# A change to a kernel

A Trainium2 kernel in raw Bass. Each change is traced through the code before it is run; then its result is given, and at the end why.

## The inputs

From the reference program:

~~~python
kernel_name = 'mk_gnn_ffn_d2_gnn_r8_30ad30'
~~~

The reference program's inputs, by name, type and shape:

~~~text
x: float32 [6250, 256]
src: int32 [100000]
dst: int32 [100000]
L0_gnn_W: float32 [256, 256]
L0_gnn_a_l: float32 [1, 4, 64]
L0_gnn_a_r: float32 [1, 4, 64]
L0_ffn_Wr: float32 [256, 8]
L0_ffn_br: float32 [8]
L0_ffn_W1: float32 [8, 256, 512]
L0_ffn_b1: float32 [8, 512]
L0_ffn_W2: float32 [8, 512, 256]
L0_ffn_b2: float32 [8, 256]
L0_ffn_gamma: float32 [256]
L0_ffn_beta: float32 [256]
L1_gnn_W1: float32 [512, 256]
L1_gnn_g1: float32 [512]
L1_gnn_b1: float32 [512]
L1_gnn_W2: float32 [256, 512]
L1_gnn_g2: float32 [256]
L1_gnn_b2: float32 [256]
L1_ffn_gate_w: float32 [256, 8]
L1_ffn_gate_b: float32 [8]
L1_ffn_w1: float32 [8, 256, 1024]
L1_ffn_b1: float32 [8, 1024]
L1_ffn_w2: float32 [8, 1024, 256]
L1_ffn_b2: float32 [8, 256]
~~~

## The kernel

This version passes the check below. Parts that the changes do not touch are left out, as marked.

~~~python
from contextlib import ExitStack
import concourse.bass as bass
from concourse import mybir
ALU = mybir.AluOpType
ACT = mybir.ActivationFunctionType
AX = mybir.AxisListType
F32 = mybir.dt.float32
F16 = mybir.dt.float16
BF16 = mybir.dt.bfloat16
I32 = mybir.dt.int32
P = 128
N = 6250
D = 256
TILES = 49
NP = TILES * P
# ... lines 16 to 18 left out
E = 100000
EP, EC = P, 782
SHORT = E - (EP - 1) * EC
PADDED = EC - SHORT
ET = 880
PAIR_BITS = 8
PAIR = 1 << PAIR_BITS
PAIRS = ET // 2
TD = 832
HALF = ET // 2
QUAD = 4
QUADS = 4
RING = QUADS * QUAD
# ... lines 32 to 37 stand in the diff
LOW = -1.0e38
FAR = -float(1 << 100)
OCT = 8
OCTS = ET // OCT
ODD = OCT // 2
ROWS = 4
TW = D + 4 + 6
RW = TW + 8
CODES = 16
KEYS = 12 + CODES
LOCALS = (ET + P - 1) // P
# ... lines 49 to 67 left out
def setup(nc, c, ctx):
    sb = lambda name, shape, dt: ctx.enter_context(nc.sbuf_tensor(name, shape, dt))
    c.iota = sb("iota", [P, ET], F32)
    c.iota16 = sb("iota16", [P, ET], F16)
    c.pidx = sb("pidx", [P, 1], F32)
    c.ident = sb("ident", [P, P], F32)
    c.ident16 = sb("ident16", [P, P], BF16)
    c.ones = sb("ones", [P, P], F32)
    c.below = sb("below", [P, P], F32)
    c.upto = sb("upto", [P, P], F32)
    c.zeros = sb("zeros", [P, EC], F32)
# ... lines 79 to 82 left out
    with nc.Block() as block:
        @block.gpsimd
        def _(pool):
# ... lines 86 to 92 left out
            nc.gpsimd.memset(c.ones[:, :], 1.0).then_inc(made, 1)
            nc.gpsimd.memset(c.zeros[:, :], 0.0).then_inc(made, 1)
# ... lines 95 to 123 left out
def stepped(eng, stages, total, u):
    whole = total // u * u
# ... lines 126 to 137 left out
def sort_edges(nc, c, x, src, dst):
    c.phase = "sort"
    sem = lambda name: nc_sem(nc, c, name)
    trio = c.trio
    place_ready, onehot, paid, spread, placed, unpacked = (
        sem(s) for s in "place_ready onehot paid spread placed unpacked".split())
    cleared, emptied_table, positioned, copied, passed, padded, beyond = (
        sem(s) for s in "cleared emptied_table positioned copied passed padded beyond".split())
    local_ready, turned, evicted, local_stored = (
        sem(s) for s in "local_ready turned evicted local_stored".split())
# ... lines 148 to 157 stand in the diff
    with ExitStack() as ctx:
        sb = lambda name, shape, dt: ctx.enter_context(nc.sbuf_tensor(f"sort_{name}", shape, dt))
        ps = lambda name, shape: ctx.enter_context(nc.psum_tensor(f"sort_{name}", shape, F32))
        keys = {t: sb(f"key_{t}", [EP, EC], I32) for t in ("src", "dst")}
# ... lines 162 to 185 stand in the diff
        ps_pos = ps("pos", [P, 2, 512])
        block = ctx.enter_context(nc.Block())
        halves = lambda t: t.rearrange("p (a b) -> p a b", a=2)
        @block.sync
        def _(sp):
            sp.wait_ge(padded, 4)
            for t, (key, other) in (("dst", (dst, src)), ("src", (src, dst))):
                for to, of in ((keys[t], key), (others[t], other)):
                    sp.dma_start(to[0:EP - 1, :], of[0:(EP - 1) * EC].rearrange("(p c) -> p c", p=EP - 1)
                                 ).then_inc(loaded[t], 16)
                    sp.dma_start(to[EP - 1:EP, 0:SHORT], of[(EP - 1) * EC:E].rearrange("(p c) -> p c", p=1)
                                 ).then_inc(loaded[t], 16)
            sp.dma_start(c.x0[0:N, :], x[:, :]).then_inc(filled, 16)
            sp.dma_start(c.x0[N:NP, :], c.zeros[0:PADS, 0:D]).then_inc(filled, 16)
            sp.dma_start(c.slots_in[0:X1 * SLOTS, :].rearrange("(p r) d -> p r d", p=P),
                         c.zeros[:, 0:D].unsqueeze(1).broadcast_to([P, X1 * SLOTS // P, D])).then_inc(filled, 16)
            sp.wait_ge(cleared, 1)
            sp.dma_start(c.slots_dst[0:P * TD, :].rearrange("(p t) w -> p t w", p=P), back[:, :, :]
                         ).then_inc(emptied_table, 16)
            sp.wait_ge(evicted, 1)
            sp.dma_start(c.codes[:, :], codes[:, :, :].rearrange("p t f -> p (t f)")).then_inc(local_stored, 16)
            sp.wait_ge(evicted, 4)
            sp.dma_start(c.locals[0:(LOCALS - 1) * P, :].rearrange("(k t) p -> t k p", t=P),
                         local[:, 0:(LOCALS - 1) * P].rearrange("t (k p) -> t k p", p=P)).then_inc(local_stored, 16)
            sp.dma_start(c.locals[(LOCALS - 1) * P:ET, :], local[0:LAST_LOCAL, (LOCALS - 1) * P:LOCALS * P]
                         ).then_inc(local_stored, 16)
            sp.wait_ge(local_stored, 48)
            sp.wait_ge(filled, 48)
# ... lines 214 to 220 stand in the diff
            pool.wait_ge(positioned, 3)
            def batch(i, s):
                pool.sem_inc(passed, 1)
                pool.tensor_copy(few[:, s, :, :].rearrange("p b w -> p w b"),
                                 trio[:, :, bass.ds((4 * i + s) * B, B)]).then_inc(copied, 1)
                pool.wait_ge(copied, 4 * i + s + 1)
                pool.sem_inc(passed, 1)
                for k in range(B):
# ... lines 229 to 233 left out
            with pool.Fori(1, FIRST // 4) as i:
                for s in range(4):
                    pool.wait_ge(sent[s], i * (16 * B))
                    batch(i, s)
            for s in range(FIRST % 4):
                pool.wait_ge(sent[s], (FIRST // 4) * (16 * B))
                batch(FIRST // 4, s)
            for s in range(4):
# ... lines 242 to 260 stand in the diff
                step(dve.tensor_copy(dst_lo[:, :], key[:, :]))
                step(dve.tensor_copy(trio[:, 1, :], oth[:, :]))
                dve.tensor_scalar(trio[:, 2, :], key[:, :], 1.0, None, ALU.add).then_inc(positioned, 1)
            else:
                step(dve.tensor_copy(plo[:, :], key[:, :]))
# ... lines 266 to 283 stand in the diff
            step(dve.tensor_copy(nt[:, :], small_i[:, 1, :]))
# ... lines 285 to 291 stand in the diff
            dve.wait_ge(ended[t], 1)
            step(dve.tensor_copy(endc[:, :], pss[0:TILES, 192:193]))
            dve.tensor_scalar(ge[:, 0:many], c.iota[0:TILES, 0:many], endc[:, 0:1], None, ALU.is_ge).then_inc(based[t], 1)
# ... lines 295 to 331 stand in the diff
            dve.memset(out_of[:, :], 0.0).then_inc(beyond, 1)
            dve.tensor_scalar(edge[:, :], c.pidx[:, :], float(EP - 1), None, ALU.is_equal).then_inc(beyond, 1)
            dve.wait_ge(beyond, 2)
            dve.tensor_scalar(out_of[:, HC - PADDED:HC], c.iota[:, 0:PADDED], float(P), float(ET * P + P - 1), ALU.mult,
# ... lines 336 to 343 stand in the diff
                                  ).then_inc(place_ready, 1)
                dve.tensor_scalar(hot[:, k, :], c.iota16[0:EP, :], ptile[:, bass.ds(t, 1)], None, ALU.is_equal)
                dve.tensor_scalar(dlo[:, k, :], c.iota16[0:EP, 0:P], dst_lo[:, bass.ds(t, 1)], None, ALU.is_equal)
                dve.tensor_scalar(dhi[:, k, :], c.iota16[0:EP, 0:TILES], dst_hi[:, bass.ds(t, 1)], None,
                                  ALU.is_equal).then_inc(onehot, 1)
            stepped(dve, [(0, factors)], EC, U)
            n = [0]
            def step(ins):
                ins.then_inc(unpacked, 1)
                n[0] += 1
                dve.wait_ge(unpacked, n[0])
# ... lines 355 to 366 left out
            for at, many, shift, low in fields:
                step(dve.tensor_scalar(u3[:, :], u2[:, :], shift, low, ALU.arith_shift_right, ALU.bitwise_and))
                step(dve.tensor_copy(field[:, :], u3[:, :]))
                step(dve.tensor_tensor(codes[:, :, at:at + many], field[:, :].unsqueeze(2).broadcast_to([P, ET, many]),
                                       c.iota[:, 0:many].unsqueeze(1).broadcast_to([P, ET, many]), ALU.is_equal))
            dve.sem_inc(evicted, 1)
            dve.wait_ge(turned, 1)
            full = (LOCALS - 5) * P
            dve.tensor_copy(local[:, 0:4 * P], ps_pos[:, 0, :]).then_inc(evicted, 1)
            dve.tensor_copy(local[:, 4 * P:4 * P + full], ps_pos[:, 1, 0:full]).then_inc(evicted, 1)
            dve.tensor_copy(local[0:LAST_LOCAL, 4 * P + full:LOCALS * P], ps_pos[0:LAST_LOCAL, 1, full:full + P]
                            ).then_inc(evicted, 1)
# ... lines 379 to 384 stand in the diff
                nc.scalar.activation(l12[:, k, 0, :], lo1[:, k, :], ACT.Copy, scale=pay1[:, bass.ds(t, 1)])
# ... lines 386 to 429 stand in the diff
                for a in range(2):
                    pe.matmul(acc[:, a, 0:HALF], c.zeros16[:, 0:P], c.zeros16[:, :], start=True, stop=False)
            pe.matmul(psd[:, 0:TILES], c.zeros16[:, 0:P], c.zeros16[:, 0:TILES], start=True, stop=False)
            def place(t, k, turn):
                pe.wait_ge(onehot, t + 1)
                pe.wait_ge(paid, t + 1)
                for m, acc in enumerate(accs):
                    for a in range(2):
# ... lines 438 to 448 left out
            for k in range(LOCALS):
                n = min(P, ET - k * P)
                at = (k % 4) * P
                last = pe.transpose(ps_pos[0:n, k // 4, at:at + P], c.loc_s[:, k * P:k * P + n], c.ident[:, :])
            last.then_inc(turned, 1)
def normalise(dve, sem, rooted, g, x, out, st, mean, rstd, var, done=0):
    tmp = var
    n = [0]
    def step(ins):
        ins.then_inc(sem, 1)
        n[0] += 1
        dve.wait_ge(sem, done + n[0])
    for k in range(UNROLL):
        last = dve.bn_stats(st[:, k, :], x[:, k, :])
# ... lines 463 to 473 left out
        last = dve.tensor_scalar(out[:, k, :], x[:, k, :], mean[:, k:k + 1], rstd[:, k:k + 1], ALU.subtract,
                                 ALU.mult)
# ... lines 476 to 478 left out
def root(pool, c, sem, rooted, passed, g, rstd, var, done=0):
# ... lines 480 to 487 left out
    def step(ins):
        ins.then_inc(tabled, 1)
        n[0] += 1
        dve.wait_ge(tabled, n[0])
# ... lines 492 to 503 left out
    for k, (at, many, shift, low) in enumerate(((12, 4, 5, 3), (16, 4, 3, 3), (20, 8, 0, 7))):
# ... lines 505 to 521 left out
def project_heads(nc, c, W, a_l, a_r):
    c.phase = "heads"
    sem = lambda name: nc_sem(nc, c, name)
    wloaded, rooted, lnstep, normed, turned, xt_made, projected, evac, passed, pieced, cut, tabled = (
        sem(s) for s in "wloaded rooted lnstep normed turned xt_made projected evac passed pieced cut tabled".split())
    xin, stored = [sem("xin0"), sem("xin1")], [sem("stored0"), sem("stored1")]
    with ExitStack() as ctx:
        sb = lambda name, shape, dt: ctx.enter_context(nc.sbuf_tensor(f"heads_{name}", shape, dt))
        ps = lambda name, shape: ctx.enter_context(nc.psum_tensor(f"heads_ps_{name}", shape, F32))
# ... lines 531 to 539 left out
        whole, five = sb("whole", [P, 2, P], I32), sb("five", [P, OCTS, 5], F32)
# ... lines 541 to 555 left out
        def _(dve):
            n = [0]
            def step(ins):
                ins.then_inc(lnstep, 1)
                n[0] += 1
                dve.wait_ge(lnstep, n[0])
# ... lines 562 to 564 left out
            for k in range(2):
                for j in range(2):
                    step(dve.tensor_tensor(prod[:, :], w[:, k, 0:D], al[:, j, :], ALU.mult))
                    at = D + 4 * (1 - j)
# ... lines 569 to 571 left out
            def pieces(g, s):
                dve.wait_ge(evac, g * UNROLL + UNROLL + 2)
                own, parts = ht[:, s, :, D:D + HEADS], ht[:, s, :, D + HEADS:TW].bitcast(BF16)
                at = 6 * g
                if isinstance(g, int) and g == GROUPS - 1:
# ... lines 577 to 579 left out
                    dve.wait_ge(cut, at + 1)
                    dve.tensor_tensor(last, last, bad[:, 0, :], ALU.add).then_inc(cut, 1)
                    dve.wait_ge(cut, at + 2)
                else:
                    dve.sem_inc(cut, 2)
                dve.tensor_copy(parts[:, :, 0:4], own).then_inc(cut, 1)
                dve.wait_ge(cut, at + 3)
                dve.tensor_tensor(rest[:, :, :], own, parts[:, :, 0:4], ALU.subtract).then_inc(cut, 1)
                dve.wait_ge(cut, at + 4)
                dve.tensor_copy(parts[:, :, 4:8], rest[:, :, :]).then_inc(cut, 1)
                dve.wait_ge(cut, at + 5)
                dve.tensor_tensor(parts[:, :, 8:12], rest[:, :, :], parts[:, :, 4:8], ALU.subtract).then_inc(cut, 1)
                dve.wait_ge(cut, at + 6)
# ... lines 593 to 653 left out
def gather_rows(pool, few, table, ring, gathered, freed, copied, passed, total=ET):
# ... lines 655 to 672 left out
def attend(nc, c):
    c.phase = "attend"
    W = HD + 1
    sem = lambda name: nc_sem(nc, c, name)
    (copied, passed, turned, evicted, spread, reduced, chain, chained, scaled, located, looked, scoring, scored,
     exped, weighed, oh_made, scattered, added, fallen, rescaled, tables, tabled) = (
        sem(s) for s in ("copied passed turned evicted spread reduced chain chained scaled located looked "
                         "scoring scored exped weighed oh_made scattered added fallen rescaled tables tabled").split())
# ... lines 681 to 684 left out
    with ExitStack() as ctx:
        sb = lambda name, shape, dt: ctx.enter_context(nc.sbuf_tensor(f"attend_{name}", shape, dt))
        ps = lambda name, shape, dt=F32: ctx.enter_context(nc.psum_tensor(f"attend_ps_{name}", shape, dt))
# ... lines 688 to 690 left out
        keys = sb("keys", [P, 2, OCT * P], BF16)
# ... lines 692 to 702 left out
        ps_key = ps("key", [P, OCT * P], BF16)
# ... lines 704 to 708 left out
        def _(sp):
            sp.sem_inc(located, 2)
            def codes(o, k, turn):
# ... lines 712 to 722 left out
        def _(pool):
            pool.memset(keys[:, :, :], 0.0).then_inc(emptied, 1)
# ... lines 725 to 795 left out
        def _(act):
# ... lines 797 to 802 left out
            def evict(o, k, turn):
                act.wait_ge(turned, o + 1 + ROWS)
                act.wait_ge(spread, o * ODD + ODD)
                nc.scalar.copy(keys[0:KEYS, k % 2, :], ps_key[0:KEYS, :]).then_inc(evicted, 1)
# ... lines 807 to 814 left out
            def weigh(lo, hi):
                def body(o, k, turn):
                    for m in range(lo, hi):
                        for h in range(HEADS):
                            last = nc.scalar.activation(wr[:, k % 2, m, h, 0:HD],
                                                        row[:, OCT * k + m, h * HD:(h + 1) * HD], ACT.Copy,
                                                        scale=wr[:, k % 2, m, h, HD:W])
# ... lines 822 to 828 left out
        def _(dve):
# ... lines 830 to 879 left out
            def score(o, k, turn):
# ... lines 881 to 889 left out
                dve.tensor_tensor(sc[:, k % 2, 2], sc[:, k % 2, 1], seen[:, :, 4:8], ALU.subtract).then_inc(scored, 1)
# ... lines 891 to 899 left out
            def rescale(o, k, turn):
                dve.wait_ge(fallen, o + 1)
                dve.wait_ge(added, o * ODD + 2)
                at = place[0].rearrange("p (h w) -> p h w", w=W)
                dve.tensor_tensor(at, at, fall[:, k, 1, :].unsqueeze(2).broadcast_to([P, HEADS, W]), ALU.mult
                                  ).then_inc(rescaled, 1)
            def add(o, k, j):
                at = place[j]
                if j == 0:
                    dve.wait_ge(rescaled, o + 1)
                dve.wait_ge(scattered, o * ODD + j + 2 * ODD + 1)
                dve.wait_ge(added, o * ODD + j + 2)
                dve.tensor_tensor(at, at, ps_sum[:, j % 2, 0:HEADS * W], ALU.add).then_inc(added, 1)
# ... lines 913 to 918 left out
def close_attention(nc, c):
    c.phase = "close"
    W = D + 4
    sem = lambda name: nc_sem(nc, c, name)
    rooted, lnstep, summed, normed, used, passed, counted, allsummed = (
        sem(s) for s in "rooted lnstep summed normed used passed counted allsummed".split())
    xin, stored = [sem("xin0"), sem("xin1")], [sem("stored0"), sem("stored1")]
    with ExitStack() as ctx:
        sb = lambda name, shape, dt: ctx.enter_context(nc.sbuf_tensor(f"close_{name}", shape, dt))
# ... lines 928 to 993 left out
def choose_experts(nc, c, Wr, br):
    c.phase = "choose"
    sem = lambda name: nc_sem(nc, c, name)
    loaded, step, given, expd = (sem(s) for s in "loaded step given expd".split())
    with ExitStack() as ctx:
        sb = lambda name, shape, dt: ctx.enter_context(nc.sbuf_tensor(f"choose_{name}", shape, dt))
# ... lines 1000 to 1002 left out
        one, two = sb("one", [P, 8], F32), sb("two", [P, 8], F32)
# ... lines 1004 to 1063 left out
def experts0(nc, c, W1, b1, W2, b2, gamma, beta):
# ... lines 1065 to 1067 left out
    sem = lambda name: nc_sem(nc, c, name)
    (wloaded, wready, rooted, lnstep, turned, xt_made, hidden, gelued, mixed, emptied, passed, step, out, copied) = (
        sem(s) for s in ("wloaded wready rooted lnstep turned xt_made hidden gelued mixed emptied passed step "
                         "out copied").split())
    xin, stored = [sem("xin0"), sem("xin1")], [sem("stored0"), sem("stored1")]
    sent = [sem(f"sent{k}") for k in range(2)]
    with ExitStack() as ctx:
        sb = lambda name, shape, dt: ctx.enter_context(nc.sbuf_tensor(f"experts0_{name}", shape, dt))
        ps = lambda name, shape: ctx.enter_context(nc.psum_tensor(f"experts0_ps_{name}", shape, F32))
# ... lines 1077 to 1187 left out
        def _(dve):
# ... lines 1189 to 1204 left out
            def body(g, s, j):
                dve.wait_ge(xin[s], 32 * j + 32)
                at = base + g * (UNROLL + 4)
# ... lines 1208 to 1226 left out
    sem = lambda name: nc_sem(nc, c, name)
    rooted, lnstep, normed, passed, step, powd, returned, unpacked = (
        sem(s) for s in "rooted lnstep normed passed step powd returned unpacked".split())
    xin, stored = [sem("xin0"), sem("xin1")], [sem("stored0"), sem("stored1")]
    with ExitStack() as ctx:
        sb = lambda name, shape, dt: ctx.enter_context(nc.sbuf_tensor(f"prep_{name}", shape, dt))
# ... lines 1233 to 1287 left out
def aggregate(nc, c, tag, table):
    c.phase = tag
    sem = lambda name: nc_sem(nc, c, name)
    copied, passed, oh_made, scattered, added = (sem(s) for s in "copied passed oh_made scattered added".split())
    gathered = [sem(f"gathered{k}") for k in range(QUADS)]
    with ExitStack() as ctx:
        few = ctx.enter_context(nc.sbuf_tensor(f"{tag}_few", [P, QUADS, QUAD], I32))
        sent = ctx.enter_context(nc.sbuf_tensor(f"{tag}_sent", [P, RING, D], F32))
        oh = ctx.enter_context(nc.sbuf_tensor(f"{tag}_oh", [P, RING, P], F32))
# ... lines 1297 to 1323 left out
            def add(q, k, turn_):
                for m in range(QUAD):
                    tile = q * QUAD + m
                    b = dve.value_load(c.buc_d[0:1, bass.ds(tile, 1)], min_val=0, max_val=TILES - 1)
                    dve.wait_ge(scattered, tile + RING + 1)
                    dve.wait_ge(added, tile + 8)
                    here = c.acc[:, bass.ds(b * D, D)]
                    dve.tensor_tensor(here, here, ps_sum[:, QUAD * (k % 2) + m, 0:D], ALU.add).then_inc(added, 1)
            skewed(dve, [(0, hots), (1, add)], TD // QUAD, QUADS)
            dve.wait_ge(added, TD + 8)
def conv_hidden(nc, c, W1t, g1, b1, W2t):
# ... lines 1335 to 1339 left out
    sem = lambda name: nc_sem(nc, c, name)
    (wloaded, scaled, turned, xt_made, hidden, statted, kept, passed, step, rooted, relued, sent, emptied, out) = (
        sem(s) for s in ("wloaded scaled turned xt_made hidden statted kept passed step rooted relued sent emptied "
                         "out").split())
    stored = [sem("stored0"), sem("stored1")]
    with ExitStack() as ctx:
        sb = lambda name, shape, dt: ctx.enter_context(nc.sbuf_tensor(f"conv_{name}", shape, dt))
        ps = lambda name, shape: ctx.enter_context(nc.psum_tensor(f"conv_ps_{name}", shape, F32))
# ... lines 1348 to 1425 left out
        def _(dve):
# ... lines 1427 to 1441 left out
            def body(g, s, j):
                for k in range(UNROLL):
                    if k == 0:
                        dve.wait_ge(stored[0], 16 * g + 16)
                    at = base + g * (UNROLL + 1)
# ... lines 1447 to 1491 left out
def close_conv(nc, c, g2, b2, gate_w, gate_b):
    c.phase = "closeconv"
    sem = lambda name: nc_sem(nc, c, name)
# ... lines 1495 to 1498 left out
    with ExitStack() as ctx:
        sb = lambda name, shape, dt: ctx.enter_context(nc.sbuf_tensor(f"closeconv_{name}", shape, dt))
        ps = lambda name, shape: ctx.enter_context(nc.psum_tensor(f"closeconv_ps_{name}", shape, F32))
# ... lines 1502 to 1507 left out
        with nc.Block() as block:
# ... lines 1509 to 1520 left out
                def add(g, s, j):
                    pe.wait_ge(scaled, g + 1)
                    for k in range(UNROLL):
                        pe.matmul(ps_m[:, 0:D], c.ones[:, :], c.acc[:, bass.ds((g * UNROLL + k) * D, D)], start=False,
                                  stop=False)
# ... lines 1526 to 1543 left out
            def _(dve):
# ... lines 1545 to 1551 left out
                def scale(g, s, j):
# ... lines 1553 to 1596 left out
        def _(dve):
# ... lines 1598 to 1600 left out
            def body(g, s, j):
                at = base + 4 * g
# ... lines 1603 to 1659 left out
def route(nc, c):
    c.phase = "route"
    sem = lambda name: nc_sem(nc, c, name)
    step, given, peed = (sem(s) for s in "step given peed".split())
    T8 = TILES * X1
    with ExitStack() as ctx:
        sb = lambda name, shape, dt: ctx.enter_context(nc.sbuf_tensor(f"route_{name}", shape, dt))
        p, e, oh, inc, tot, before, tmp = (sb(n, [P, T8], F32) for n in "p e oh inc tot before tmp".split())
        mx, sm, pm, idx, pos, kept, to, node = (sb(n, [P, TILES], F32) for n in "mx sm pm idx pos kept to node".split())
# ... lines 1669 to 1733 left out
    sem = lambda name: nc_sem(nc, c, name)
# ... lines 1735 to 1737 left out
        sb = lambda name, shape, dt: ctx.enter_context(nc.sbuf_tensor(f"dispatch_{name}", shape, dt))
# ... lines 1739 to 1769 left out
def experts1(nc, c, w1, b1, w2, b2):
# ... lines 1771 to 1774 left out
    sem = lambda name: nc_sem(nc, c, name)
    (turned, xt_made, hidden, relued, mixed, emptied, wfree, yfree, passed) = (
        sem(s) for s in "turned xt_made hidden relued mixed emptied wfree yfree passed".split())
    loaded, stored = [sem("loaded0"), sem("loaded1")], [sem("stored0"), sem("stored1")]
    with ExitStack() as ctx:
        sb = lambda name, shape, dt: ctx.enter_context(nc.sbuf_tensor(f"experts1_{name}", shape, dt))
        ps = lambda name, shape: ctx.enter_context(nc.psum_tensor(f"experts1_ps_{name}", shape, F32))
# ... lines 1782 to 1794 left out
        def _(sp):
            def load(e, s, j):
                sp.wait_ge(wfree, e + 1)
                one = bass.ds(e, 1)
# ... lines 1799 to 1881 left out
def combine(nc, c, out):
    c.phase = "combine"
    BIG = 3.4028234663852886e38
    sem = lambda name: nc_sem(nc, c, name)
    copied, passed, summed, step, gated = (sem(s) for s in "copied passed summed step gated".split())
    xin, got, stored = ([sem(f"{n}0"), sem(f"{n}1")] for n in ("xin", "got", "stored"))
    with ExitStack() as ctx:
        sb = lambda name, shape, dt: ctx.enter_context(nc.sbuf_tensor(f"combine_{name}", shape, dt))
        x, y, z, o = (sb(n, [P, 2, UNROLL * D], F32) for n in "xyzo")
        fill = sb("fill", [P, 3, UNROLL * D], F32)
        mask = sb("mask", [P, 2, 3, UNROLL * D], I32)
# ... lines 1893 to 1939 left out
        def _(act):
            act.sem_inc(stored[0], 16)
            act.sem_inc(stored[1], 16)
            def weigh(g, s, j):
                act.wait_ge(got[s], 16 * UNROLL * j + 16 * UNROLL)
                act.wait_ge(summed, g + 1)
                for k in range(UNROLL):
                    last = nc.scalar.activation(tiles(z, s)[:, k], tiles(y, s)[:, k], ACT.Copy,
                                                scale=c.gate[:, bass.ds(g * UNROLL + k, 1)])
                last.then_inc(gated, 1)
            def store(g, s):
                act.wait_ge(summed, g + 3)
                if isinstance(g, int):
                    at = g * UNROLL * P
# ... lines 1954 to 1969 left out
def build(nc, a, out):
    c = Ctx()
    with ExitStack() as ctx:
# ... lines 1973 to 1975 left out
        sb = lambda name, shape, dt: ctx.enter_context(nc.sbuf_tensor(name, shape, dt))
# ... lines 1977 to 1979 left out
        c.codes = dram("codes", [P, ET * CODES], BF16)
# ... lines 1981 to 1984 left out
        c.buc_d = sb("buc_d", [1, TD], I32)
# ... lines 1986 to 1989 left out
        with ExitStack() as early:
            c.trio = early.enter_context(nc.sbuf_tensor("trio", [EP, 3, EC], I32))
# ... lines 1992 to 2046 left out
~~~

## The check

Each version is built for the chip and then run in the instruction-level simulator with its race detector on. The run must end, and the outputs must be finite and agree with the reference within bounds. A version can fail by a data race, a semaphore race, a deadlock, NaN or inf, wrong values, a read of memory that it has not written, or a refusal by the build. The simulator fills memory that was never written with NaN and refuses most reads of bytes that still belong to an earlier tile.

## Change 1, to the kernel above

~~~diff
--- before.py
+++ after.py
@@ -32,6 +32,9 @@
 DONE = 16 * QUAD
 BATCH = 17
 LATER = 2 * GROUPS
+BOTH = (TILES + 1) // 2
+MIDDLE = 14
+LOW_BITS, ONE, SECOND = 11, 4, 4096
 FIRST = EC // BATCH - LATER
 HEADS, HD = 4, 64
 ZROW = NP - 1
@@ -148,10 +151,14 @@
     filled = sem("filled")
     sent = [sem(f"sent{s}") for s in range(4)]
     loaded = {"dst": sem("loaded_dst"), "src": sem("loaded_src")}
-    split, counted, summed, based, ended, table, masked, scanned, picked, usedhit, pos_whole = (
+    split, totalled, summed, based, ended, table, masked, scanned, picked, usedhit, pos_whole = (
         {t: sem(f"{s}_{t}") for t in ("dst", "src")}
-        for s in ("split counted summed based ended table masked scanned picked usedhit "
+        for s in ("split totalled summed based ended table masked scanned picked usedhit "
                   "pos_whole").split())
+    tailed, offset, diagonal, shifted = (
+        {t: sem(f"{s}_{t}") for t in ("dst", "src")}
+        for s in "tailed offset diagonal shifted".split())
+    given = sem("given")
     U = 4
     B = BATCH
     HC = EC // 2
@@ -162,24 +169,34 @@
         others = {t: sb(f"oth_{t}", [EP, EC], I32) for t in ("src", "dst")}
         tmp_i = sb("tmp_i", [EP, EC], I32)
         pay1, pay2 = sb("pay1", [EP, EC], F32), sb("pay2", [EP, EC], F32)
-        hi16, mask = sb("hi16", [EP, EC], F16), sb("mask", [EP, 2, EC], F16)
+        hi16 = {t: sb(f"hi16_{t}", [EP, EC], F16) for t in ("src", "dst")}
+        both16 = {t: sb(f"both16_{t}", [EP, EC], F16) for t in ("src", "dst")}
+        shift = {t: sb(f"shift_{t}", [EP, EC], I32) for t in ("src", "dst")}
+        masks = sb("masks", [EP, 2 * BOTH, EC], F16)
+        tail, tail_i = sb("tail", [EP, BOTH], F32), sb("tail_i", [EP, BOTH, 2], I32)
+        off_i, off_parts = sb("off_i", [EP, 2, 2 * BOTH], I32), sb("off_parts", [EP, 2 * BOTH, 2], F32)
+        diag = sb("diag", [EP, 4, 2, EP], F16)
         cum, hit = sb("cum", [EP, 2, EC], F32), sb("hit", [EP, 2, EC], F32)
         plo, ptile = sb("plo", [EP, EC], F32), sb("ptile", [EP, EC], F32)
+        turn_lo, turn_at = sb("turn_lo", [EP, EC], F32), sb("turn_at", [EP, EC], F32)
         dst_lo, dst_hi = sb("dst_lo", [EP, EC], F32), sb("dst_hi", [EP, EC], F32)
-        tot = sb("tot", [EP, TILES], F32)
+        tot = sb("tot", [EP, BOTH, 2], F32)
         out_of, edge = sb("out_of", [EP, HC], F32), sb("edge", [EP, 1], F32)
         small_i = sb("small_i", [P, 2, TILES], I32)
-        nt, inc, off = (sb(n, [P, TILES], F32) for n in ("nt", "inc", "off"))
+        nt, inc = (sb(n, [P, TILES], F32) for n in ("nt", "inc"))
+        off = sb("off", [P, 2 * BOTH], F32)
         col_i, col_f, endc = sb("col_i", [TILES, 2], I32), sb("col_f", [TILES, 1], F32), sb("endc", [TILES, 1], F32)
         ge = sb("ge", [TILES, TD], F32)
         lo1 = sb("lo1", [EP, U, P], F16)
         l12 = sb("l12", [EP, U, 2, P], F16)
         hot = sb("hot", [EP, U, ET], F16)
         dlo, dhi = sb("dlo", [EP, U, P], F16), sb("dhi", [EP, U, TILES], F16)
-        u1, u2, u3 = (sb(n, [P, ET], I32) for n in ("u1", "u2", "u3"))
         few = sb("few", [EP, 4, B, 3], I32)
-        field, local = sb("field", [P, ET], F32), sb("local", [P, LOCALS * P], F16)
-        codes = sb("codes", [P, ET, CODES], BF16)
+        room = masks[:, :, :].rearrange("p b c -> p (b c)")
+        codes = room[:, 0:ET * CODES].bitcast(BF16).rearrange("p (t f) -> p t f", f=CODES)
+        u1, u2, u3, field = (room[:, ET * (CODES + 2 * k):ET * (CODES + 2 * k + 2)].bitcast(dt)
+                             for k, dt in enumerate((I32, I32, I32, F32)))
+        local = room[:, ET * (CODES + 8):ET * (CODES + 8) + LOCALS * P]
         back = sb("back", [P, TD, 2], I32)
         accs = [ps("acc1", [P, 2, 512]), ps("acc2", [P, 2, 512])]
         psd, pss = ps("psd", [P, 512]), ps("pss", [P, 512])
@@ -214,7 +231,7 @@
         @block.gpsimd
         def _(pool):
             for t in ("dst", "src"):
-                pool.memset(keys[t][:, SHORT:EC], NP).then_inc(padded, 1)
+                pool.memset(keys[t][:, SHORT:EC], NP + P).then_inc(padded, 1)
                 pool.memset(others[t][:, SHORT:EC], 0).then_inc(padded, 1)
             pool.memset(back[:, :, :], 0).then_inc(cleared, 1)
             pool.wait_ge(emptied_table, 16)
@@ -242,19 +259,27 @@
                 pool.wait_ge(sent[s], 16 * B * (FIRST // 4 + (s < FIRST % 4)))
         bits = {"dst": 7, "src": PAIR_BITS}
         runs = {"dst": TD, "src": PAIRS}
-        def dve_positions(dve, t, bucket_of):
-            n = [0]
-            whole, many = float(1 << bits[t]), runs[t]
+        ranks = {"dst": ps_pos, "src": accs[0]}
+        steps = {"dst": [0], "src": [0]}
+        def stepper(t):
+            n = steps[t]
             def step(ins):
                 ins.then_inc(split[t], 1)
                 n[0] += 1
-                dve.wait_ge(split[t], n[0])
+                dve_of[0].wait_ge(split[t], n[0])
+            return step
+        dve_of = [None]
+        def dve_keys(dve, t):
+            step = stepper(t)
             key, oth = keys[t], others[t]
             dve.wait_ge(loaded[t], 64)
             step(dve.tensor_scalar(tmp_i[:, :], key[:, :], 7, None, ALU.arith_shift_right))
-            step(dve.tensor_copy(hi16[:, :], tmp_i[:, :]))
+            step(dve.tensor_copy(hi16[t][:, :], tmp_i[:, :]))
             if t == "dst":
                 step(dve.tensor_copy(dst_hi[:, :], tmp_i[:, :]))
+            step(dve.tensor_scalar(shift[t][:, :], tmp_i[:, :], 1, None, ALU.bitwise_and))
+            step(dve.tensor_scalar(tmp_i[:, :], key[:, :], 8, None, ALU.arith_shift_right))
+            step(dve.tensor_copy(both16[t][:, :], tmp_i[:, :]))
             step(dve.tensor_scalar(key[:, :], key[:, :], 127, None, ALU.bitwise_and))
             step(dve.tensor_scalar(oth[:, :], oth[:, :], -1.0, float(ZROW), ALU.mult, ALU.add))
             if t == "dst":
@@ -266,18 +291,47 @@
                 step(dve.tensor_scalar(tmp_i[:, :], oth[:, :], 7, None, ALU.bitwise_and))
                 step(dve.tensor_scalar(oth[:, :], oth[:, :], 3, None, ALU.arith_shift_right))
                 step(dve.tensor_copy(pay2[:, :], oth[:, :]))
-                step(dve.tensor_scalar(cum[:, 0, :], plo[:, :], 8.0, 8.0, ALU.mult, ALU.add))
-                step(dve.tensor_tensor(pay1[:, :], cum[:, 0, :], tmp_i[:, :], ALU.add))
-            dve.sem_inc(counted[t], 2)
-            def count(b, q):
-                dve.wait_ge(counted[t], b + 1)
-                dve.tensor_scalar(mask[:, q, :], hi16[:, :], c.iota[0:EP, bass.ds(b, 1)], 0.0, ALU.is_equal, ALU.add,
-                                  accum_out=tot[:, bass.ds(b, 1)]).then_inc(counted[t], 1)
-            with dve.Fori(0, TILES // 2) as i:
-                count(2 * i, 0)
-                count(2 * i + 1, 1)
-            count(TILES - 1, 0)
-            dve.wait_ge(counted[t], TILES + 2)
+                step(dve.tensor_scalar(ptile[:, :], plo[:, :], 8.0, 8.0, ALU.mult, ALU.add))
+                step(dve.tensor_tensor(pay1[:, :], ptile[:, :], tmp_i[:, :], ALU.add))
+        def dve_rank(dve, t, first, last):
+            def marks(q):
+                if t == "src":
+                    dve.wait_ge(shifted["dst"], 4 * q + 12)
+                for b, one in ((2 * q, ONE), (2 * q + 1, SECOND)):
+                    dve.tensor_scalar(masks[:, bass.ds(b, 1), :].rearrange("p a c -> p (a c)"), hi16[t][:, :],
+                                      c.iota[0:EP, bass.ds(b, 1)], float(one), ALU.is_equal, ALU.mult
+                                      ).then_inc(masked[t], 1)
+            def both(q, k, more):
+                dve.wait_ge(masked[t], 2 * q + 2)
+                dve.wait_ge(tailed[t], q + 1)
+                dve.wait_ge(picked[t], q + 1)
+                dve.tensor_tensor_scan(cum[:, k, :], masks[:, bass.ds(2 * q, 1), :].rearrange("p a c -> p (a c)"),
+                                       masks[:, bass.ds(2 * q + 1, 1), :].rearrange("p a c -> p (a c)"), 0.0,
+                                       ALU.add, ALU.add).then_inc(scanned[t], 1)
+                if more:
+                    marks(q + 1)
+                dve.wait_ge(scanned[t], q + 1)
+                dve.tensor_copy(tail[:, bass.ds(q, 1)], cum[:, k, EC - 1:EC]).then_inc(tailed[t], 1)
+                dve.wait_ge(usedhit[t], q + 1)
+                dve.scalar_tensor_tensor(out=hit[:, k, :], in0=both16[t][:, :], scalar=c.iota[0:EP, bass.ds(q, 1)],
+                                         in1=cum[:, k, :], op0=ALU.is_equal, op1=ALU.mult).then_inc(picked[t], 1)
+            if first == 0:
+                dve.sem_inc(picked[t], 2)
+                dve.sem_inc(tailed[t], 2)
+                marks(0)
+            with dve.Fori(first // 2, last // 2) as i:
+                both(2 * i, 0, True)
+                both(2 * i + 1, 1, True)
+            if last == BOTH - 1:
+                both(BOTH - 1, 0, False)
+        def dve_offsets(dve, t, bucket_of):
+            step = stepper(t)
+            whole, many = float(1 << bits[t]), runs[t]
+            dve.wait_ge(tailed[t], BOTH + 2)
+            step(dve.tensor_copy(tail_i[:, :, 1], tail[:, :]))
+            step(dve.tensor_scalar(tail_i[:, :, 0], tail_i[:, :, 1], 2, 1023, ALU.arith_shift_right, ALU.bitwise_and))
+            step(dve.tensor_scalar(tail_i[:, :, 1], tail_i[:, :, 1], 12, None, ALU.arith_shift_right))
+            dve.tensor_copy(tot[:, :, :], tail_i[:, :, :]).then_inc(totalled[t], 1)
             dve.wait_ge(summed[t], 1)
             step(dve.tensor_scalar(small_i[:, 0, :], pss[:, 64:64 + TILES], whole - 1.0, None, ALU.add))
             step(dve.tensor_scalar(small_i[:, 1, :], small_i[:, 0, :], bits[t], None, ALU.arith_shift_right))
@@ -285,7 +339,16 @@
             step(dve.tensor_tensor_scan(inc[:, :], nt[:, :], c.zeros[:, 0:TILES], 0.0, ALU.add, ALU.add))
             step(dve.tensor_tensor(inc[:, :], inc[:, :], nt[:, :], ALU.subtract))
             step(dve.tensor_scalar(inc[:, :], inc[:, :], whole, -1.0, ALU.mult, ALU.add))
-            step(dve.tensor_tensor(off[0:EP, :], inc[0:EP, :], pss[0:EP, 0:TILES], ALU.add))
+            step(dve.tensor_tensor(off[0:EP, 0:TILES], inc[0:EP, :], pss[0:EP, 0:TILES], ALU.add))
+            step(dve.tensor_copy(off_i[:, 0, :], off[:, :]))
+            step(dve.tensor_scalar(off_i[:, 1, :], off_i[:, 0, :], LOW_BITS, None, ALU.arith_shift_right))
+            step(dve.tensor_scalar(off_i[:, 0, :], off_i[:, 0, :], (1 << LOW_BITS) - 1, None, ALU.bitwise_and))
+            parts = off_parts[:, :, :].rearrange("p (q e) w -> p w q e", e=2)
+            for w, unit in ((0, 1), (1, 1 << LOW_BITS)):
+                for e, one in ((0, ONE), (1, SECOND)):
+                    step(dve.tensor_scalar(parts[:, w, :, e], off_i[:, w, :].rearrange("p (q e) -> p q e", e=2)[:, :, e],
+                                           float(unit) / one, None, ALU.mult))
+            dve.sem_inc(offset[t], 1)
             step(dve.tensor_scalar(col_i[:, 0:1], pss[0:TILES, 128:129], whole - 1.0, None, ALU.add))
             step(dve.tensor_scalar(col_i[:, 1:2], col_i[:, 0:1], bits[t], None, ALU.arith_shift_right))
             dve.tensor_copy(col_f[:, :], col_i[:, 1:2]).then_inc(based[t], 1)
@@ -295,37 +358,30 @@
             dve.wait_ge(table[t], 1)
             if t == "dst":
                 step(dve.tensor_copy(bucket_of[0:1, :].rearrange("p (a b) -> p a b", a=2), accs[0][0:1, :, 0:many // 2]))
+                dve.sem_inc(given, 1)
             else:
-                step(dve.tensor_copy(bucket_of[0:1, :], accs[0][0:1, 0, 0:PAIRS]))
-            if t == "src":
-                step(dve.tensor_copy(c.whose[:, :], accs[0][:, 0, 0:PAIRS]))
-            def mark(b, q):
-                dve.tensor_scalar(mask[:, q, :], hi16[:, :], c.iota[0:EP, bass.ds(b, 1)], None,
-                                  ALU.is_equal).then_inc(masked[t], 1)
-            def bucket(b, q):
-                dve.wait_ge(masked[t], b + 1)
-                dve.tensor_tensor_scan(cum[:, q, :], mask[:, q, :], c.zeros[0:EP, :], off[0:EP, bass.ds(b, 1)],
-                                       ALU.add, ALU.add).then_inc(scanned[t], 1)
-                dve.wait_ge(picked[t], b + 1)
-                mark(b + 1, 1 - q)
-                dve.wait_ge(scanned[t], b + 1)
-                dve.wait_ge(usedhit[t], b + 1)
-                dve.tensor_tensor(hit[:, q, :], mask[:, q, :], cum[:, q, :], ALU.mult).then_inc(picked[t], 1)
-            dve.sem_inc(picked[t], 1)
-            mark(0, 0)
-            with dve.Fori(0, TILES // 2) as i:
-                bucket(2 * i, 0)
-                bucket(2 * i + 1, 1)
-            bucket(TILES - 1, 0)
+                step(dve.tensor_copy(bucket_of[0:1, :], psd[0:1, 0:PAIRS]))
+                step(dve.tensor_copy(c.whose[:, :], psd[:, 0:PAIRS]))
+        def dve_positions(dve, t):
+            step = stepper(t)
+            key, oth = keys[t], others[t]
             dve.wait_ge(pos_whole[t], 1)
-            step(dve.tensor_copy(halves(tmp_i[:, :]), ps_pos[0:EP, :, 0:HC]))
+            step(dve.tensor_copy(halves(tmp_i[:, :]), ranks[t][0:EP, :, 0:HC]))
+            step(dve.tensor_scalar(key[:, :], tmp_i[:, :], 2, 1023, ALU.arith_shift_right, ALU.bitwise_and))
+            step(dve.tensor_scalar(tmp_i[:, :], tmp_i[:, :], 12, None, ALU.arith_shift_right))
+            step(dve.tensor_tensor(tmp_i[:, :], tmp_i[:, :], key[:, :], ALU.subtract))
+            step(dve.tensor_tensor(tmp_i[:, :], tmp_i[:, :], shift[t][:, :], ALU.mult))
+            step(dve.tensor_tensor(key[:, :], key[:, :], tmp_i[:, :], ALU.add))
+            dve.wait_ge(shifted[t], 2 * TILES + 9)
+            step(dve.tensor_tensor(halves(tmp_i[:, :]), halves(key[:, :]), accs[1][0:EP, :, 0:HC], ALU.add))
             step(dve.tensor_scalar(key[:, :], tmp_i[:, :], 127, None, ALU.bitwise_and))
-            step(dve.tensor_copy(plo[:, :], key[:, :]))
+            lo, at = (plo, ptile) if t == "src" else (turn_lo, turn_at)
+            step(dve.tensor_copy(lo[:, :], key[:, :]))
             step(dve.tensor_scalar(key[:, :], tmp_i[:, :], 7, None, ALU.arith_shift_right))
-            step(dve.tensor_copy(ptile[:, :], key[:, :]))
+            step(dve.tensor_copy(at[:, :], key[:, :]))
             if t == "dst":
-                step(dve.tensor_scalar(cum[:, 0, :], plo[:, :], float(TD), None, ALU.mult))
-                step(dve.tensor_tensor(trio[:, 0, :], cum[:, 0, :], ptile[:, :], ALU.add))
+                step(dve.tensor_scalar(turn_lo[:, :], turn_lo[:, :], float(TD), None, ALU.mult))
+                step(dve.tensor_tensor(trio[:, 0, :], turn_lo[:, :], turn_at[:, :], ALU.add))
                 dve.sem_inc(positioned, 2)
         @block.vector
         def _(dve):
@@ -336,8 +392,18 @@
                               ALU.add).then_inc(beyond, 1)
             dve.wait_ge(beyond, 3)
             dve.tensor_scalar(out_of[:, :], out_of[:, :], edge[:, 0:1], None, ALU.mult).then_inc(beyond, 1)
-            dve_positions(dve, "dst", c.buc_d)
-            dve_positions(dve, "src", c.buc_s)
+            dve_of[0] = dve
+            dve.memset(off[:, :], 0.0).then_inc(beyond, 1)
+            dve.wait_ge(beyond, 5)
+            dve_keys(dve, "dst")
+            dve_rank(dve, "dst", 0, BOTH - 1)
+            dve_offsets(dve, "dst", c.buc_d)
+            dve_keys(dve, "src")
+            dve_rank(dve, "src", 0, MIDDLE)
+            dve_positions(dve, "dst")
+            dve_rank(dve, "src", MIDDLE, BOTH - 1)
+            dve_offsets(dve, "src", c.buc_s)
+            dve_positions(dve, "src")
             def factors(t, k, turn):
                 dve.wait_ge(spread, t + 1)
                 dve.tensor_scalar(lo1[:, k, :], c.iota16[0:EP, 0:P], plo[:, bass.ds(t, 1)], None, ALU.is_equal
@@ -379,6 +445,18 @@
             step(dve.tensor_scalar(c.idx_s[:, ET:ET + RING], u2[:, 0:RING], 0.0, None, ALU.mult))
         @block.scalar
         def _(act):
+            def spread_out(t, b, k):
+                act.wait_ge(shifted[t], 2 * b + 2)
+                for w in range(2):
+                    nc.scalar.activation(diag[:, k, w, :], c.ident[0:EP, 0:EP], ACT.Copy,
+                                         scale=off_parts[:, bass.ds(b, 1), w]).then_inc(diagonal[t], 1)
+            for t in ("dst", "src"):
+                act.wait_ge(offset[t], 1)
+                with act.Fori(0, TILES // 4) as i:
+                    for k in range(4):
+                        spread_out(t, 4 * i + k, k)
+                for b in range(TILES // 4 * 4, TILES):
+                    spread_out(t, b, b % 4)
             def pay(t, k, turn):
                 act.wait_ge(place_ready, t + 1)
                 act.wait_ge(spread, t + 1)
@@ -386,44 +464,92 @@
                 nc.scalar.activation(l12[:, k, 1, :], lo1[:, k, :], ACT.Copy, scale=pay2[:, bass.ds(t, 1)]
                                      ).then_inc(paid, 1)
             stepped(act, [(0, pay)], EC, U)
-        def pe_positions(pe, t):
-            pe.sem_inc(usedhit[t], 2)
-            pe.wait_ge(counted[t], TILES + 2)
-            pe.matmul(pss[0:EP, 0:TILES], c.below[0:EP, 0:EP], tot[:, :], start=True, stop=True)
-            pe.matmul(pss[:, 64:64 + TILES], c.ones[0:EP, :], tot[:, :], start=True, stop=True)
-            pe.matmul(pss[0:TILES, 128:129], tot[:, :], c.ones[0:EP, 0:1], start=True, stop=True
+        def empty_ranks(pe, t):
+            for a in range(2):
+                pe.matmul(ranks[t][0:EP, a, 0:HC], c.zeros[0:EP, 0:EP], c.zeros[0:EP, 0:HC], start=True, stop=False)
+        def add_rank(pe, t, q, k):
+            pe.wait_ge(picked[t], q + 3)
+            for a in range(2):
+                last = pe.matmul(ranks[t][0:EP, a, 0:HC], c.ident[0:EP, 0:EP], hit[:, k, a * HC:(a + 1) * HC],
+                                 start=False, stop=False)
+            last.then_inc(usedhit[t], 1)
+        def whole_ranks(pe, t):
+            for a in range(2):
+                last = pe.matmul(ranks[t][0:EP, a, 0:HC], c.zeros[0:EP, 0:EP], c.zeros[0:EP, 0:HC], start=False,
+                                 stop=True)
+            last.then_inc(pos_whole[t], 1)
+        def totals(pe, t):
+            pe.wait_ge(totalled[t], 1)
+            every = tot[:, :, :].rearrange("p q e -> p (q e)")[:, 0:TILES]
+            pe.matmul(pss[0:EP, 0:TILES], c.below[0:EP, 0:EP], every, start=True, stop=True)
+            pe.matmul(pss[:, 64:64 + TILES], c.ones[0:EP, :], every, start=True, stop=True)
+            pe.matmul(pss[0:TILES, 128:129], every, c.ones[0:EP, 0:1], start=True, stop=True
                       ).then_inc(summed[t], 1)
             pe.wait_ge(based[t], 1)
             pe.matmul(pss[0:TILES, 192:193], c.upto[0:TILES, 0:TILES], col_f[:, :], start=True,
                       stop=True).then_inc(ended[t], 1)
             pe.wait_ge(based[t], 2)
-            banks = {"dst": 2, "src": 1}[t]
-            each = runs[t] // banks
-            for a in range(banks):
-                last = pe.matmul(accs[0][:, a, 0:each], c.ones[0:TILES - 1, :],
-                                 ge[0:TILES - 1, a * each:(a + 1) * each], start=True, stop=True)
+            if t == "dst":
+                for a in range(2):
+                    last = pe.matmul(accs[0][:, a, 0:TD // 2], c.ones[0:TILES - 1, :],
+                                     ge[0:TILES - 1, a * (TD // 2):(a + 1) * (TD // 2)], start=True, stop=True)
+            else:
+                last = pe.matmul(psd[:, 0:PAIRS], c.ones[0:TILES - 1, :], ge[0:TILES - 1, 0:PAIRS], start=True, stop=True)
             last.then_inc(table[t], 1)
+        def empty_offsets(pe, t):
             pe.wait_ge(beyond, 4)
-            pe.matmul(ps_pos[0:EP, 0, 0:HC], c.zeros[0:EP, 0:EP], c.zeros[0:EP, 0:HC], start=True, stop=False)
-            pe.matmul(ps_pos[0:EP, 1, 0:HC], c.ident[0:EP, 0:EP], out_of[:, :], start=True, stop=False)
-            def add(b, q):
-                pe.wait_ge(picked[t], b + 2)
+            if t == "src":
+                pe.wait_ge(positioned, 3)
+            pe.matmul(accs[1][0:EP, 0, 0:HC], c.zeros[0:EP, 0:EP], c.zeros[0:EP, 0:HC], start=True, stop=False)
+            pe.matmul(accs[1][0:EP, 1, 0:HC], c.ident[0:EP, 0:EP], out_of[:, :], start=True, stop=False)
+        def add_offset(pe, t, b, k):
+            for w in range(2):
+                pe.wait_ge(diagonal[t], 2 * b + w + 1)
                 for a in range(2):
-                    last = pe.matmul(ps_pos[0:EP, a, 0:HC], c.ident[0:EP, 0:EP], hit[:, q, a * HC:(a + 1) * HC],
+                    last = pe.matmul(accs[1][0:EP, a, 0:HC], diag[:, k, w, :],
+                                     masks[:, bass.ds(b, 1), a * HC:(a + 1) * HC].rearrange("p a c -> p (a c)"),
                                      start=False, stop=False)
-                last.then_inc(usedhit[t], 1)
-            with pe.Fori(0, TILES // 2) as i:
-                add(2 * i, 0)
-                add(2 * i + 1, 1)
-            add(TILES - 1, 0)
+                last.then_inc(shifted[t], 1)
+        def whole_offsets(pe, t):
             for a in range(2):
-                last = pe.matmul(ps_pos[0:EP, a, 0:HC], c.zeros[0:EP, 0:EP], c.zeros[0:EP, 0:HC], start=False,
+                last = pe.matmul(accs[1][0:EP, a, 0:HC], c.zeros[0:EP, 0:EP], c.zeros[0:EP, 0:HC], start=False,
                                  stop=True)
-            last.then_inc(pos_whole[t], 1)
+            last.then_inc(shifted[t], 1)
         @block.tensor
         def _(pe):
-            pe_positions(pe, "dst")
-            pe_positions(pe, "src")
+            for t in ("dst", "src"):
+                pe.sem_inc(usedhit[t], 2)
+                pe.sem_inc(shifted[t], 8)
+            empty_ranks(pe, "dst")
+            with pe.Fori(0, BOTH // 2) as i:
+                add_rank(pe, "dst", 2 * i, 0)
+                add_rank(pe, "dst", 2 * i + 1, 1)
+            add_rank(pe, "dst", BOTH - 1, 0)
+            whole_ranks(pe, "dst")
+            totals(pe, "dst")
+            empty_offsets(pe, "dst")
+            pe.wait_ge(given, 1)
+            empty_ranks(pe, "src")
+            with pe.Fori(0, TILES // 8) as i:
+                for q in range(2):
+                    for k in range(4):
+                        add_offset(pe, "dst", 8 * i + 4 * q + k, k)
+                    add_rank(pe, "src", 2 * i + q, q)
+            add_offset(pe, "dst", TILES - 1, 0)
+            whole_offsets(pe, "dst")
+            pe.sem_inc(shifted["dst"], 1)
+            with pe.Fori(TILES // 8, BOTH // 2) as i:
+                add_rank(pe, "src", 2 * i, 0)
+                add_rank(pe, "src", 2 * i + 1, 1)
+            add_rank(pe, "src", BOTH - 1, 0)
+            whole_ranks(pe, "src")
+            totals(pe, "src")
+            empty_offsets(pe, "src")
+            with pe.Fori(0, TILES // 4) as i:
+                for k in range(4):
+                    add_offset(pe, "src", 4 * i + k, k)
+            add_offset(pe, "src", TILES - 1, 0)
+            whole_offsets(pe, "src")
             pe.sem_inc(spread, U)
             pe.wait_ge(onehot, 1)
             for acc in accs:
~~~

### Trace

1. The diff, in order.
   - Constants: BOTH=25, MIDDLE=14, LOW_BITS=11, ONE=4, SECOND=4096.
   - Semaphores: `counted` goes; `totalled`, `tailed`, `offset`, `diagonal`, `shifted` (per key) and `given` come.
   - SBUF: per-key `hi16`, `both16`, `shift`; `masks` [128,50,782] F16; `tail`, `tail_i`, `off_i`, `off_parts`, `diag`, `turn_lo`, `turn_at`. `codes`, `u1..u3`, `field` and `local` become views of `masks`.
   - Pool: key padding becomes NP+P.
   - Vector: `dve_keys`, `dve_rank`, `dve_offsets`, `dve_positions`, interleaved across the two keys.
   - Scalar: builds `diag` in four slots.
   - Tensor: ranks go into `ps_pos` (dst) or `accs[0]` (src), offsets into `accs[1]`, the src table into `psd`.

2. Space. New in bytes: masks 78200, both16 3128, extra hi16 1564, shift 6256, turn pair 6256, diag 2048, small ones about 1100. Gone: mask 3128, u/field 14080, codes 28160, local 1792. Growth is about 51 KB. The printed sort tensors sum to about 172.1 KB, trio adds 9.4 KB, and the visible constants about 11 KB. The persistent tensors in build stand in left-out lines, so no total can be formed. PSUM is 4+1+1+2 = 8 banks, as before.

3. Views of `masks`. The last is `local`, elements 880*24=21120 to 22016, below 50*782=39100. The bitcast starts, 880*(16+2k) F16 elements, are multiples of 4 bytes. Are masks still read when these are written? The last reader is `add_offset(pe, "src", 48, 0)`. Vector waits `shifted["src"]` at 2*49+9=107 before `factors`, and 8+98+1=107 with no surplus. Closed.

4. Encoding. The scan adds both masks: 4*even + 4096*odd. A row holds at most 782 entries, so 3128 < 4096 and the total is about 3.2M < 2^24. `tail_i` takes (x>>2)&1023, then x>>12. `tot` is (q,e), so column 2q+e is bucket b. Positions use (x>>12 − even)*shift + even, with shift = hi&1. This gives the inclusive count, and the −1 is already in `off`. Exact.

5. Offsets in F16. Low part ≤2047, scaled by 1/4 or 1/4096: 11 significant bits, smallest 2^-12, a normal F16. High part ≤55, scaled by 512 or 0.5: at most 28160. off=−1 splits as 2047 and −1, and 2047−2048=−1. Multiplied by the mask value 4 or 4096, the result is whole and exact in the FP32 sum. `off` column 49 is zeroed by the memset and `beyond` 5 before it is copied.

6. Padding. Key 6400 gives hi=50, both16=25; masks cover b 0..49 and ranks q 0..24, so nothing matches. The old 6272 would have matched b=49, which explains the change. Low bits stay 0, and `dst_hi`=50 matches none of 49 columns. The place comes from `out_of` in `accs[1]`, which positions adds. Closed.

7. Rank loop. `picked` starts at 2. both(0) waits 1, both(13) waits 14 (q=0..11 picked), both(24) waits 25. The cum and hit slots are q%2. `usedhit` ≥ q+1, starting at 2, means add q−2 is done; for q=13 that is q=11. `masked` ≥ 2q+2 covers both masks. `scanned` precedes the tail copy and the hit. PE waits `picked` q+3, exactly hit q. Same-engine dependences all have waits.

8. Src marks over dst masks: `dve.wait_ge(shifted["dst"], 4 * q + 12)`. Offsets 2q and 2q+1 done give 8+2(2q+2)=4q+12. Deadlock? PE issues 4(r+1) offsets before src rank r. Vector at both(q) needs 2q+4 for `marks(q + 1)`: q=0 needs 4 and has 4; q=11 needs 26 and has 48. both(13) needs ranks through 11, the last in PE's Fori(0,6). PE then runs offset 48 and `whole_offsets`, with no Vector input outstanding. `dve_positions(dve, "dst")` then sees 107. marks(24) needs 108, which the extra `pe.sem_inc(shifted["dst"], 1)` supplies. No cycle.

9. Is that extra increment ordered? `last.then_inc(shifted[t], 1)` in `whole_offsets` is attached to a matmul, and the bare `sem_inc` follows with no wait between. Vector waits for 107 before reading `accs[1]`. The skill's PSUM page says a sequencer increment can fire before an earlier matmul completes. So 106 plus the bare one can make 107 while the closing zero matmul still writes `accs[1]`. This is a real hazard on the chip if `sem_inc` is of that class; the printed code does not show its lowering.

10. How close is it? When both(13) gets `usedhit` 14, PE has four F16 matmuls and two zero FP32 matmuls left. Vector still does the hit over 782 columns, a PSUM copy and five whole-width steps before the wait. At about 1 ns per element each takes close to 0.8 µs, some 5 µs in all, while PE needs a few µs at most. Vector normally arrives with the value at 108. The closing matmul adds zero, so the values would survive anyway. Only a detector that separates the bare increment from the attached one would object.

11. Diagonals. Scalar waits `shifted` 2b+2; slot b%4 was last used by b−4, at 8+2(b−4)+2=2b+2. PE waits `diagonal` 2b+w+1: 1 and 2 for b=0, 97 and 98 for b=48. `off_parts` is rewritten for src only after the dst offsets were consumed, and each of those waited for its diagonal. The scale is a [128,1] FP32 operand and legal.

12. PSUM. `given` follows Vector's completed read of `accs[0]` before `empty_ranks(pe, "src")`. `positioned` 3 (1 from keys, 2 after waited steps) precedes the rewrite of `accs[1]` for src. `psd` is read by Vector before `onehot` 1, which PE awaits before clearing psd and accs. `ps_pos` is read while PE works in other banks. `pss` is rewritten for src only after `totalled["src"]`, past all dst reads. Each rank and offset accumulation starts with start=True over 391 columns of its own bank and 128 partitions. Closed.

13. Buffers across keys. `plo` and `ptile` hold src data while dst positions use `turn_lo` and `turn_at`. `tmp_i` is free at each reuse because every step is waited. `tail` for dst is read before src writes it. `hit` for dst is consumed before `summed["dst"]`. `beyond` 4 is the `out_of` product, since Vector completes in order and the memset is 5. All columns of `tot`, `off_i` and `off_parts` are written before they are read.

14. Weighing. Arithmetic, slots, banks and progress all close. The riskiest access is Vector's read of `accs[1]` after `shifted["dst"]` 107, with the surplus bare increment of step 9. It would give a semaphore race if the detector counts a bare increment apart from matmul completions; by timing, the read follows the matmul. The unseen SBUF total is a second, smaller risk. The forecast leans to a pass, held by the `whole_offsets` increment that comes first in PE's order.

Verdict before the run: it passes the check (chance of passing: 62 in 100).

### Result

The version failed with a semaphore race.

~~~text
SemaphoreRace: DVE (I-979) waits for semaphore $153 sort_shifted_dst >= 107, which can be met by PE (I-1884) (incremented it to 105), PE (I-1887) (incremented it to 106), PE (I-1889) (incremented it to 107) and also by PE (I-1884) (incremented it to 105), PE (I-1887) (incremented it to 106), PE (I-1890) (incremented it to 108): on hardware the wait may pass after either.
~~~

## Trying a fix

Step 9 found it. I-979 is `dve.wait_ge(shifted[t], 2 * TILES + 9)`. I-1889 is the closing matmul of `whole_offsets`, and I-1890 the bare `pe.sem_inc(shifted["dst"], 1)`. The increment that `marks(24)` needs must follow that matmul's completion.

~~~diff
--- before.py
+++ after.py
@@ -538,4 +538,5 @@
             add_offset(pe, "dst", TILES - 1, 0)
             whole_offsets(pe, "dst")
+            pe.wait_ge(shifted["dst"], 2 * TILES + 9)
             pe.sem_inc(shifted["dst"], 1)
             with pe.Fori(TILES // 8, BOTH // 2) as i:
~~~

Before the bare increment, 8 + 98 + 1 = 107 is reached only by completed matmuls, so Vector's wait can no longer count it in place of the closing one. The new wait needs only Tensor work already issued, so it adds no deadlock, and `marks(24)` still gets 108. No space changes. A second fault, hidden in the later src part or in the views of `masks`, remains the main risk, so a pass is likely but not certain. Chance of passing: 82 in 100.

The patched version passed the check.

The run confirms that a Tensor wait at 107 before the bare increment removes the race, and it shows no second fault. The patched version was not run on a chip. The patch cures the fault and keeps the whole change. It gives up Tensor's running on into the later src ranks before the closing matmul completes. "reached only by completed matmuls" is false of the first 8, which the bare `pe.sem_inc(shifted[t], 8)` supplies. "must follow that matmul's completion" goes with Vector's wait at 107: a wait for the full 108 would count the bare increment too.

## Why change 1 failed

The simulator's race rule decides: an increment that a wait did not count is safe when it is ordered after that wait or after the increments that the wait counted, and otherwise not if it can meet the wait in place of one of them. The surplus one was ordered after neither. Before the change, the last matmul of the position sum gave the only increment of `pos_whole[t]`, and Vector waited for that full count.

On a chip, Vector could read `accs[1]` during the closing writes, where an overlap in one bank raises `PSUM_COLLISION`.

The trace in hindsight. Step 9 found the exact pair and saw that 106 plus the bare increment makes 107. It then left the matter open because "the printed code does not show its lowering", although the PSUM page it cites classes semaphore ops as sequencer instructions. Step 10 went wrong: "Vector normally arrives with the value at 108" used estimated timing as if it were an order. A semaphore race concerns which increments can meet the wait, and `2 * TILES + 9` is one short of the dst total of 108. That subtraction, together with the bare increment that no wait separated from the matmul's, showed it.

"the values would survive anyway" was also false as a safety claim, since it ignored a PSUM bank collision between PE's write and Vector's read. For the same reason the "banks" that step 14 called closed were not. Step 14 then made the verdict depend on whether the detector tells the increments apart and forecast a pass, leaning on "PE's order", which is an order of issue and does not order the two increments. Step 3's claim of no surplus for src stands: its total was exactly 107. The SBUF total that step 14 kept as a second risk is unchanged by the repair, and the patched version passed.

To carry over. When a bare `sem_inc` is added after a matmul's `then_inc` on the same semaphore, compare every wait with the full count: a wait below it may be met with the bare increment in place of one that it counted, unless the bare one is ordered after that wait or after the increments that the wait counted. Neither timing nor a zero-valued matmul closes that.
